# A change to a kernel

A Trainium2 kernel in raw Bass for eight cores. Each change is traced through the code before it is run; then its result is given, and at the end why.

## The inputs

From the reference program:

~~~python
kernel_name = 'mk_seq_preln_d1_jaxref_2048_6dfbfe'
def setup_inputs(seed: int = 0):
    np.random.seed(seed)
    _w = jnp.asarray
    def _L0_attn_setup():
        import jax, jax.numpy as jnp
        import numpy as np
        IN_FEATURES = 2048
        HEAD_NUM = 64
        D = IN_FEATURES // HEAD_NUM
        SCALE = float(np.sqrt(D))
        key = jax.random.key(seed)
        ks = jax.random.split(key, 9)
        F = IN_FEATURES
        x = jax.random.normal(ks[0], (4, 1024, F), dtype=jnp.float32)
        w = lambda k: jax.random.normal(k, (F, F), dtype=jnp.float32) * 0.02
        b = lambda k: jax.random.normal(k, (F,), dtype=jnp.float32) * 0.01
        return {'x': x, 'Wq': w(ks[1]), 'bq': b(ks[2]), 'Wk': w(ks[3]), 'bk': b(ks[4]), 'Wv': w(ks[5]), 'bv': b(ks[6]), 'Wo': w(ks[7]), 'bo': b(ks[8])}
    _L0_attn_in = _L0_attn_setup()
    def _L0_ffn_setup():
        import jax, jax.numpy as jnp
        import numpy as np
        DIM = 2048
        HID = 5632
        ZERO_POINT = 128.0
        def _qlinear(x, wq, scale):
            W = (wq.astype(jnp.float32) - ZERO_POINT) * scale[:, None]
            return jnp.einsum('bsd,hd->bsh', x, W)
        key = jax.random.key(seed)
        ks = jax.random.split(key, 7)
        B, S = (4, 2048)
        sg = jax.random.uniform(ks[1], (HID,)) * (0.02 / np.sqrt(DIM)) + 0.0001
        su = jax.random.uniform(ks[3], (HID,)) * (0.02 / np.sqrt(DIM)) + 0.0001
        sd = jax.random.uniform(ks[5], (DIM,)) * (0.02 / np.sqrt(HID)) + 0.0001
        return {'x': jax.random.normal(ks[0], (B, S, DIM), dtype=jnp.float32), 'wq_gate': jax.random.randint(ks[2], (HID, DIM), 0, 256, dtype=jnp.int32), 's_gate': sg, 'wq_up': jax.random.randint(ks[4], (HID, DIM), 0, 256, dtype=jnp.int32), 's_up': su, 'wq_down': jax.random.randint(ks[6], (DIM, HID), 0, 256, dtype=jnp.int32), 's_down': sd}
    _L0_ffn_in = _L0_ffn_setup()
    _d = {
        "L0_attn_x": _L0_attn_in["x"],
        "L0_attn_Wq": _L0_attn_in["Wq"],
        "L0_attn_bq": _L0_attn_in["bq"],
        "L0_attn_Wk": _L0_attn_in["Wk"],
        "L0_attn_bk": _L0_attn_in["bk"],
        "L0_attn_Wv": _L0_attn_in["Wv"],
        "L0_attn_bv": _L0_attn_in["bv"],
        "L0_attn_Wo": _L0_attn_in["Wo"],
        "L0_attn_bo": _L0_attn_in["bo"],
        "L0_ffn_wq_gate": _L0_ffn_in["wq_gate"],
        "L0_ffn_s_gate": _L0_ffn_in["s_gate"],
        "L0_ffn_wq_up": _L0_ffn_in["wq_up"],
        "L0_ffn_s_up": _L0_ffn_in["s_up"],
        "L0_ffn_wq_down": _L0_ffn_in["wq_down"],
        "L0_ffn_s_down": _L0_ffn_in["s_down"],
    }
    _x0 = _d["L0_attn_x"]
    _d["L0_attn_x"] = jax.random.normal(jax.random.fold_in(jax.random.key(seed), 1), (2, 4096, 2048), dtype=_x0.dtype)
    del _x0
    return _d
~~~

## The kernel

This version passes the check below. Parts that the changes do not touch are left out, as marked.

~~~python
import math
import numpy as np
import concourse.bass as bass
import concourse.mybir as mybir
from concourse.bass_utils import run_bass_kernel_spmd
F32 = mybir.dt.float32
BF16 = mybir.dt.bfloat16
I32 = mybir.dt.int32
AF = mybir.ActivationFunctionType
ALU = mybir.AluOpType
AX = mybir.AxisListType
D = 2048
HID = 5632
NH = 32
NP = 16
TB = 4096
TO = 1024
INVS = 1.0 / math.sqrt(32.0)
EPS = 1e-5
NHC = 44
GRP = 8
NB = 32 * NP
# ... lines 23 to 37 left out
VORD = [[i for part in ORDER0 for (w, i, _) in part if w == "v"]] + \
       [[i for (w, i, _) in ORDER1 if w == "v"]] * (NP - 1)
# ... lines 40 to 45 left out
for _p in range(NP):
# ... lines 47 to 54 left out
EV0 = [0]
for (_, _w, _) in GR:
    EV0.append(EV0[-1] + EVAC[_w])
NG = len(GR)
# ... lines 59 to 61 left out
def target(b):
# ... lines 63 to 65 left out
    if w == NP - 1:
        return (NP - 1) * PER - LATE + min(LATE, 10 * (x + 1))
    return w * PER - LATE + (PER * (x + 1) + 31) // 32
def ends(order, done_by, slots):
    out = [[] for _ in range(slots)]
    done = x = 0
    for (p, w, i, sides) in order:
        for k in range(SIZE[w]):
            for (s, j) in sides:
                if s == k:
                    done += 1
                    while done_by(x) < done:
                        x += 1
                    out[x].append((p,) + side(j))
            done += 1
            while done_by(x) < done:
# ... lines 82 to 84 left out
def quota0(tt):
    if tt < 4:
        return 0
    g = tt // 4 - 1
    return sum(matmuls(o) for o in ORDER0[:g]) + (matmuls(ORDER0[g]) * (tt % 4 + 1) + 3) // 4
ENDS = ends([(p, w, i, s) for p in range(1, NP) for (w, i, s) in ORDER1], target, NB)
ENDS0 = ends([(0, w, i, s) for o in ORDER0[:7] for (w, i, s) in o], quota0, 32)
assert all(b % 32 <= 30 for b in range(NB) for g in ENDS[b] if g[1] == "t")
LASTG = [GIX[(p, w, i)] for p in range(NP) for (w, i) in (("q", 1), ("k", 7), ("v", 7))]
GROUPS = [list(range(g0, min(g0 + GRP, NHC))) for g0 in range(0, NHC, GRP)]
def build():
    nc = bass.Bass("TRN2", target_bir_lowering=False)
    xb = nc.dram_tensor("xb", [TB, D], F32, kind="ExternalInput")
    wq = nc.dram_tensor("wq", [16, 128, D], F32, kind="ExternalInput")
    wk = nc.dram_tensor("wk", [16, 128, D], F32, kind="ExternalInput")
    wv = nc.dram_tensor("wv", [16, 128, D], F32, kind="ExternalInput")
    wo = nc.dram_tensor("wo", [4, 128, 16 * 512], F32, kind="ExternalInput")
    bq = nc.dram_tensor("bq", [D], F32, kind="ExternalInput")
    bk = nc.dram_tensor("bk", [D], F32, kind="ExternalInput")
    bv = nc.dram_tensor("bv", [D], F32, kind="ExternalInput")
    bo = nc.dram_tensor("bo", [D], F32, kind="ExternalInput")
    wg = nc.dram_tensor("wg", [NHC, D, 128], I32, kind="ExternalInput")
    wu = nc.dram_tensor("wu", [NHC, D, 128], I32, kind="ExternalInput")
    wd = nc.dram_tensor("wd", [NHC, 128, D], I32, kind="ExternalInput")
    sg = nc.dram_tensor("sg", [HID], F32, kind="ExternalInput")
    su = nc.dram_tensor("su", [HID], F32, kind="ExternalInput")
    sd = nc.dram_tensor("sd", [D], F32, kind="ExternalInput")
# ... lines 112 to 117 stand in the diff
        a = off[0] if at is None else at
        t = nc.alloc_sbuf_tensor_at(name, shape, dtype, offset=a)
        if at is None:
            per = mybir.dt.size(dtype)
            for s in shape[1:]:
                per *= s
            off[0] = a + ((per + 31) // 32) * 32
        return t
    identb = alloc("identb", [128, 128], BF16)
    identf = alloc("identf", [128, 128], F32)
    swapf = alloc("swapf", [128, 128], F32)
    onesd = alloc("onesd", [128, 128], BF16)
    biasB = [alloc("biasB0", [128, 2], F32), alloc("biasB1", [128, 2], F32)]
    bqs = alloc("bqs", [128, 16], F32)
    bks = alloc("bks", [128, 16], F32)
    bvs = alloc("bvs", [128, 16], F32)
    kqm = alloc("kqm", [128, 12], F32)
    kmx = alloc("kmx", [128, 2], F32)
    qmx = alloc("qmx", [128, 2], F32)
    nprod = alloc("nprod", [128, 2], F32)
    nbig = alloc("nbig", [128, 2], F32)
    nlog = alloc("nlog", [128, 2], F32)
    nroot = alloc("nroot", [128, 2], F32)
    stat = [alloc("stat0", [128, 24], F32), alloc("stat1", [128, 24], F32)]
# ... lines 142 to 147 stand in the diff
    epst = alloc("epst", [128, 1], F32)
    n128 = alloc("n128", [128, 1], F32)
    neg1 = alloc("neg1", [128, 1], F32)
    P_END = off[0]
    R1 = ((P_END + 63) // 64) * 64
    R2 = R1 + 32768
    R3 = R2 + 32768
    FL = R3 + 65536
    lnxT = alloc("lnxT", [128, 16 * TB], BF16, at=R1)
    off[0] = FL
    kk, vv, qq, pt, wb = [None] * 2, [None] * 2, [None] * 2, [None] * 2, [None] * 2
    VC = 64 + 32 * 192
    kk[0] = alloc("kk0", [128, TB], BF16)
    vv[0] = alloc("vv0", [128, VC], BF16)
    wb[0] = alloc("wb0", [128, D], BF16)
# ... lines 163 to 165 left out
    qq[0] = [alloc("qq00", [128, TO], BF16), alloc("qq01", [128, TO], BF16)]
    LA = off[0]
    kk[1] = alloc("kk1", [128, TB], BF16)
    pt[0] = alloc("pt0", [128, 2 * TO], BF16)
    pt[1] = alloc("pt1", [128, 2 * TO], BF16)
    vv[1] = alloc("vv1", [128, VC], BF16)
    qq[1] = [alloc("qq10", [128, TO], BF16), alloc("qq11", [128, TO], BF16)]
    LB = off[0]
    avs = alloc("avs", [128, TO], F32)
    rcp = alloc("rcp", [128, 512], F32)
    fst = alloc("fst", [128, TO], BF16)
    assert off[0] <= 229344, off[0]
    xst = [alloc("xst%d" % i, [128, D], F32, at=LA + 8192 * i) for i in range(3)]
    lnst = [alloc("lnst%d" % i, [128, D], BF16, at=LA + 24576 + 4096 * i) for i in range(2)]
    assert LA + 32768 <= LB
# ... lines 181 to 213 stand in the diff
    kq4 = kqm[:, 8:12].rearrange("p (h g) -> p h g", g=2)
    def weight(p, w):
        n = 3 * p + "qkv".index(w)
        return (wb[0], wb[1], wv0)[n] if n < 3 else wb[(n - 3) % 2]
    def wload(p, w):
        n = 3 * p + "qkv".index(w)
        return d_w[n % 3], 16 * (n // 3 + 1)
    from contextlib import ExitStack
    ctx = ExitStack()
    def sem(name):
        return ctx.enter_context(nc.semaphore(name))
    g_set, g_ident, d_rows, p_rows, a_cols = (sem(n) for n in ("g_set", "g_ident", "d_rows", "p_rows", "a_cols"))
    d_x = [sem("d_x0"), sem("d_x1"), sem("d_x2")]
    v_st, v_ag, a_lnv, a_rs, v_nm, a_ln = (sem(n) for n in ("v_st", "v_ag", "a_lnv", "a_rs", "v_nm", "a_ln"))
    p_lt, v_lt, a_lt = sem("p_lt"), sem("v_lt"), sem("a_lt")
    d_w = [sem("d_w0"), sem("d_w1"), sem("d_w2")]
    p_mm, v_ev, g_sq, g_one = sem("p_mm"), sem("v_ev"), sem("g_sq"), sem("g_one")
    d_v = [sem("d_v0"), sem("d_v1")]
# ... lines 232 to 243 stand in the diff
        def turn_values(p, g):
            n, s = GIX[(p, "v", g)], VORD[p].index(g) % 2
            e.wait_ge(v_ev, EV0[n + 1])
            if g == VORD[p][0]:
                e.wait_ge(g_one, min(p, 1) + 1)
            e.dma_start_transpose(out=vch[p % 2][:, 4 * g:4 * g + 4, 0:128],
                                  in_=vts[s][:, :]).then_inc(d_v[s], 16)
        turned = 0
        for g in range(32):
            if g >= 3:
                e.wait_ge(a_ln, g - 2)
            e.dma_start(out=xst[g % 3][:, :], in_=xb[g * 128:(g + 1) * 128, :]).then_inc(d_x[g % 3], 16)
            if g >= 11 and g % 4 == 3:
                turn_values(0, turned)
                turned += 1
        for g in range(turned, 8):
            turn_values(0, g)
        for w in range(NP):
            if w >= 1:
                for g in VORD[w][4:]:
                    turn_values(w, g)
                e.wait_ge(v_fn, 8 * w)
                e.dma_start(out=featd[w - 1], in_=fst[:, :]).then_inc(d_f, 16)
            if w + 1 < NP:
                for g in VORD[w + 1][:4]:
# ... lines 269 to 283 stand in the diff
                        in_=wg[hc].rearrange("(c p) x -> p c x", p=128)).then_inc(d_g[hc % 2], 16)
# ... lines 285 to 296 stand in the diff
    def gpsimd(e):
        def load_weight(p, w):
            n = 3 * p + "qkv".index(w)
            if n >= 3:
                e.wait_ge(p_mm, LASTG[n - 2 if n >= 5 else n - 3] + 1)
            e.dma_start(out=weight(p, w)[:, :], in_=WT[w][p]).then_inc(wload(p, w)[0], 16)
        def square(p, x):
            i = NORM0[x]
            if i < 8:
                e.wait_ge(v_ev, EV0[GIX[(p, "k", i % 4 + 4)] + 1])
                src_ = kk[p % 2][:, (i // 4) * 2048 + (i % 4) * 512:(i // 4) * 2048 + (i % 4 + 1) * 512]
            else:
                e.wait_ge(v_ev, EV0[GIX[(p, "q", i % 2)] + 1])
                src_ = qq[p % 2][(i - 8) // 2][:, (i % 2) * 512:(i % 2 + 1) * 512]
            if x >= 2:
                e.wait_ge(p_mm, GIX[(p, "n", NORM0[x - 2])] + 1)
            elif p >= 1:
                e.wait_ge(p_mm, GIX[(p - 1, "n", NORM0[x + 10])] + 1)
            e.tensor_tensor(out=sq[x % 2][:, :], in0=src_, in1=src_, op=ALU.mult).then_inc(g_sq, 1)
        for t_, val in ((identb[:, :], 0.0), (identf[:, :], 0.0), (swapf[:, :], 0.0),
                        (epst[:, :], EPS), (n128[:, :], -128.0), (neg1[:, :], -1.0),
# ... lines 318 to 320 left out
        for dst, src in ((ldst[0:16, 0:128], bq), (ldst[32:48, 0:128], bk), (ldst[64:80, 0:128], bv),
                         (lds2[0:44, 0:128], sg), (lds2[64:108, 0:128], su)):
            e.dma_start(out=dst, in_=src.ap().rearrange("(a c) -> a c", c=128)).then_inc(d_rows, 16)
        e.affine_select(out=identb[:, :], in_=identb[:, :], compare_op=ALU.not_equal, fill=1.0,
# ... lines 325 to 337 left out
            e.wait_ge(g_set, 10 + r // 32)
        e.memset(vv[0][:, :], 1.0).then_inc(g_one, 1)
        load_weight(1, "q")
        for x in range(12):
            square(0, x)
        load_weight(1, "k")
        e.wait_ge(p_lt, 64)
        e.memset(vv[1][:, :], 1.0).then_inc(g_one, 1)
        for p in range(1, NP):
            load_weight(p, "v")
            for x in range(10):
                square(p, x)
            if p + 1 < NP:
                load_weight(p + 1, "q")
            for x in range(10, 12):
# ... lines 353 to 388 stand in the diff
        def empty(p, w, i):
            n = GIX[(p, w, i)]
            ps = bkf(BANK[n])
            e.wait_ge(p_mm, n + 1)
            if w == "q":
                for h in range(2):
                    for r in (0, 64):
                        e.tensor_scalar(out=qq[p % 2][h][r:r + 64, i * 512:(i + 1) * 512],
                                        in0=ps[h * 64:(h + 1) * 64, :],
                                        scalar1=bqs[h * 64:(h + 1) * 64, p:p + 1], scalar2=INVS,
                                        op0=ALU.add, op1=ALU.mult).then_inc(v_ev, 1)
            elif w == "k":
                for h in range(2):
                    e.tensor_scalar(out=half(p, h, i), in0=ps[h * 64:(h + 1) * 64, :],
                                    scalar1=bks[h * 64:(h + 1) * 64, p:p + 1], scalar2=None,
                                    op0=ALU.add).then_inc(v_ev, 1)
            elif w == "v":
                s, k = VORD[p].index(i) % 2, 4 * p + VORD[p].index(i) // 2
                if k >= 1:
                    e.wait_ge(d_v[s], 16 * k)
                e.tensor_scalar(out=vts[s][:, :], in0=ps, scalar1=bvs[:, p:p + 1], scalar2=None,
                                op0=ALU.add).then_inc(v_ev, 1)
            elif w == "n":
                if i == NORM0[0] and p >= 1:
                    e.wait_ge(v_mx, 2 * p)
                e.reduce_max(out=kqm[:, i:i + 1], in_=ps, axis=AX.X).then_inc(v_ev, 1)
                if i == NORM0[11]:
                    e.wait_ge(v_ev, EV0[n + 1])
# ... lines 417 to 421 left out
                    if p >= 1:
                        e.wait_ge(v_ev, EV0[GIX[(p - 1, "t", 0)] + 1])
                    e.tensor_tensor(out=nprod[:, :], in0=kmx[:, :], in1=qmx[:, :],
                                    op=ALU.mult).then_inc(v_pr, 1)
            else:
# ... lines 427 to 429 left out
                e.tensor_tensor(out=nbig[:, :], in0=ps[:, 0:2], in1=nprod[:, :],
                                op=ALU.max).then_inc(v_ev, 1)
        for s in range(34):
            if s < 32:
# ... lines 434 to 436 left out
                for i in range(4):
                    e.bn_stats(out=stat[s % 2][:, 6 * i:6 * i + 6],
# ... lines 439 to 443 left out
                e.bn_aggr(out=mv[s % 2][:, :], in_=stat[s % 2][:, :]).then_inc(v_ag, 1)
            if 1 <= s <= 32:
# ... lines 446 to 450 left out
                e.scalar_tensor_tensor(out=negmr[g % 2][:, :], in0=mv[g % 2][:, 0:1], scalar=-1.0,
                                       in1=rstd[g % 2][:, :], op0=ALU.mult,
                                       op1=ALU.mult).then_inc(v_nm, 1)
            if s >= 2:
                g = s - 2
                e.wait_ge(p_lt, 2 * g + 1)
                e.tensor_copy(out=lnx4[:, 0:8, g * 128:(g + 1) * 128],
                              in_=bkb(2 * (g % 2)).rearrange("p (c t) -> p c t", t=128)).then_inc(v_lt, 1)
# ... lines 459 to 465 left out
        def copy_out(d):
            e.wait_ge(p_av, 16 * (d + 1))
            if d >= 1:
                e.wait_ge(v_fn, 4 * d)
            e.tensor_copy(out=avs[:, :], in_=bkf(4, 2)).then_inc(v_av, 1)
        def divide(d, k):
# ... lines 472 to 475 left out
            e.wait_ge(v_av, d + 1)
            if x >= 2:
                e.wait_ge(v_fn, x - 1)
            e.reciprocal(out=r, in_=avs[n0:n0 + 64, c:c + 256]).then_inc(v_rc, 1)
            e.wait_ge(v_rc, x + 1)
            if p == NP - 1:
                dst = featsT[f0:f0 + 64, p * TO + c:p * TO + c + 256]
            else:
                dst = fst[f0:f0 + 64, c:c + 256]
                if p >= 1:
                    e.wait_ge(d_f, 16 * p)
            e.tensor_tensor(out=dst, in0=avs[f0:f0 + 64, c:c + 256], in1=r,
                            op=ALU.mult).then_inc(v_fn, 1)
        for b in range(NB):
            w, x = b // 32, b % 32
            if b >= 16 and b % 16 == 0:
                copy_out(b // 16 - 1)
            for (p, kind, i) in ENDS[b]:
# ... lines 494 to 536 stand in the diff
                e.wait_ge(p_u, hc + 1)
                e.wait_ge(a_si, hc + 1)
                e.scalar_tensor_tensor(out=gub[:, jj * 1024:(jj + 1) * 1024], in0=bkf(2, 2),
                                       scalar=suc[:, hc:hc + 1], in1=gsil[:, :], op0=ALU.mult,
                                       op1=ALU.mult).then_inc(v_gu, 1)
            for it in range(16):
                qt, fh = it // 2, it % 2
                r = res[:, qt * D + fh * 1024:qt * D + (fh + 1) * 1024]
                e.wait_ge(p_d, gi * 16 + it + 1)
                if gi >= 1:
                    e.wait_ge(v_d, (gi - 1) * 16 + it + 1)
# ... lines 548 to 564 stand in the diff
                e.wait_ge(a_nr, p)
            e.activation(out=nlog[:, :], in_=nbig[:, :], func=AF.Ln, bias=0.0,
                         scale=1.0).then_inc(a_nl, 1)
            e.wait_ge(a_nl, p + 1)
            if p >= 1:
                e.wait_ge(a_bb, p)
            e.activation(out=nroot[:, :], in_=nlog[:, :], func=AF.Exp, bias=0.0,
                         scale=0.5).then_inc(a_nr, 1)
            e.wait_ge(a_nr, p + 1)
            if p >= 2:
                e.wait_ge(a_ex, 64 * (p - 1))
            e.activation(out=biasB[p % 2][:, :], in_=nroot[:, :], func=AF.Identity, bias=neg1[:, :],
                         scale=-1.0).then_inc(a_bb, 1)
        e.wait_ge(p_rows, 2)
        e.activation(out=bqs[:, :], in_=bkf(0)[:, 0:16], func=AF.Copy, bias=0.0,
                     scale=INVS).then_inc(a_cols, 1)
        for dst, src in ((bks, bkf(0)[:, 32:48]), (bvs, bkf(0)[:, 64:80]), (sgc, bkf(2)[:, 0:NHC]),
                         (suc, bkf(2)[:, 64:64 + NHC])):
            e.copy(out=dst[:, :], in_=src).then_inc(a_cols, 1)
        e.wait_ge(a_cols, 5)
        e.wait_ge(g_set, 8)
        for s in range(34):
            if s < 32:
# ... lines 588 to 590 left out
                e.activation(out=lnv[s % 2][:, :], in_=mv[s % 2][:, 1:2], func=AF.Ln, bias=epst[:, :],
                             scale=1.0).then_inc(a_lnv, 1)
# ... lines 593 to 596 left out
                e.activation(out=rstd[s % 2][:, :], in_=lnv[s % 2][:, :], func=AF.Exp, bias=0.0,
                             scale=-0.5).then_inc(a_rs, 1)
            if 1 <= s <= 32:
# ... lines 600 to 604 left out
                e.activation(out=lnst[g % 2][:, :], in_=xst[g % 3][:, :], func=AF.Identity,
                             bias=negmr[g % 2][:, :], scale=rstd[g % 2][:, :]).then_inc(a_ln, 1)
            if s >= 2:
                g = s - 2
                e.wait_ge(p_lt, 2 * g + 2)
                e.copy(out=lnx4[:, 8:16, g * 128:(g + 1) * 128],
                       in_=bkb(2 * (g % 2) + 1).rearrange("p (c t) -> p c t", t=128)).then_inc(a_lt, 1)
        bias(0)
        for b in range(NB):
            w, x = b // 32, b % 32
            if x == 0:
                e.wait_ge(a_bb, w + 1)
            for qh in range(2):
                i = 2 * b + qh
                e.wait_ge(p_qk, i + 1)
                if b >= 2:
                    e.wait_ge(p_av, b - 1)
                e.activation(out=pt[b % 2][:, qh * TO:(qh + 1) * TO], in_=bkf(2 * qh, 2), func=AF.Exp,
# ... lines 623 to 648 stand in the diff
            e.activation(out=gsil[:, :], in_=bkf(0, 2), func=AF.Silu, bias=0.0,
                         scale=sgc[:, hc:hc + 1]).then_inc(a_si, 1)
    def tensor(e):
        e.wait_ge(g_ident, 2)
        e.wait_ge(d_rows, 80)
        e.transpose(bkf(0)[:, 0:128], ldst[:, :], identf[:, :]).then_inc(p_rows, 1)
        e.transpose(bkf(2)[:, 0:128], lds2[:, :], identf[:, :]).then_inc(p_rows, 1)
        def group(p, w, i):
            n = GIX[(p, w, i)]
            if PREV[n] is not None:
                e.wait_ge(v_ev, EV0[PREV[n] + 1])
            return bkf(BANK[n])
        def norm(p, i):
            x = NORM0.index(i)
# ... lines 663 to 666 left out
            e.matmul(ps, onesd[:, :], sq[x % 2][:, :], start=True, stop=True).then_inc(p_mm, 1)
        def swap(p):
# ... lines 669 to 672 left out
            e.matmul(ps[:, 0:2], swapf[:, :], nprod[:, :], start=True, stop=True).then_inc(p_mm, 1)
        def produce(p, order):
            for (w, i, sides) in order:
                if w == "t":
                    swap(p)
                    yield
                    continue
# ... lines 680 to 686 left out
                for fi in range(16):
                    for (step, s) in sides:
                        if step == fi and s == "t":
                            swap(p)
                            yield
                        elif step == fi:
                            norm(p, s)
                            yield
                    m = e.matmul(ps, wt[:, fi * 128:(fi + 1) * 128],
                                 lnxT[:, fi * TB + i * 512:fi * TB + (i + 1) * 512],
                                 start=(fi == 0), stop=(fi == 15))
                    if fi == 15:
                        m.then_inc(p_mm, 1)
                    yield
        def produce_all():
            for p in range(1, NP):
# ... lines 703 to 707 left out
        for tt in range(32):
            e.wait_ge(a_ln, tt + 1)
            if tt == 0:
                e.wait_ge(a_cols, 5)
            if tt >= 2:
                e.wait_ge(v_lt, tt - 1)
                e.wait_ge(a_lt, tt - 1)
            for hf in range(2):
                for j in range(8):
                    fi = 8 * hf + j
                    t = e.transpose(bkb(2 * (tt % 2) + hf)[:, j * 128:(j + 1) * 128],
                                    lnst[tt % 2][:, fi * 128:(fi + 1) * 128], identb[:, :])
                t.then_inc(p_lt, 1)
            if tt >= 4:
                g, k = tt // 4 - 1, tt % 4
                if k == 0:
                    part = produce(0, ORDER0[g])
                go(part, quota0(tt) - quota0(tt - 1))
        go(produce(0, ORDER0[7]), matmuls(ORDER0[7]))
        def scores(b):
# ... lines 728 to 732 left out
            if x == 0:
                e.wait_ge(v_ev, EV0[GIX[(w, "k", 7)] + 1])
                e.wait_ge(v_ev, EV0[GIX[(w, "q", 1)] + 1])
            for qh in range(2):
                if b >= 1:
                    e.wait_ge(a_ex, 2 * (b - 1) + qh + 1)
                for th in range(2):
                    r = 64 * th
                    c = h * 2048 + j * 128
                    t = e.matmul(bkf(2 * qh + th), kk[w % 2][r:r + 64, c:c + 128],
# ... lines 743 to 745 left out
        def weighted(b):
            w, x = b // 32, b % 32
            h, j = x // 16, x % 16
            e.wait_ge(a_ex, 2 * b + 2)
            if h == 0 and j % 4 == 0:
                for g in (j // 4, 4 + j // 4):
                    k = VORD[w].index(g)
                    e.wait_ge(d_v[k % 2], 16 * (4 * w + k // 2 + 1))
            if j == 0 and b >= 16:
                e.wait_ge(v_av, b // 16)
            for th in range(2):
                c = 192 * (j + 16 * th) + 128 * h
                for qh in range(2):
                    t = e.matmul(bkf(4 + qh), vv[w % 2][:, c:c + 128],
                                 pt[b % 2][:, qh * TO + th * 512:qh * TO + (th + 1) * 512],
                                 start=(j == 0 and th == 0), stop=(j == 15 and th == 1))
            t.then_inc(p_av, 1)
        part = produce_all()
        for b in range(NB):
            scores(b)
            if b >= 1:
# ... lines 767 to 828 stand in the diff
                        t = e.matmul(bkf(pb + nh),
                                     gub[:, jj * 1024 + qt * 128:jj * 1024 + (qt + 1) * 128],
                                     wdb[:, c0:c0 + 512], start=(jj == 0), stop=(jj == len(grp) - 1))
                t.then_inc(p_d, 1)
    with nc.Block() as blk:
        blk.sync(sync)
        blk.gpsimd(gpsimd)
        blk.vector(vector)
        blk.scalar(scalar)
        blk.tensor(tensor)
    ctx.close()
    return nc
def prep_inputs(L0_attn_x, L0_attn_Wq, L0_attn_bq, L0_attn_Wk, L0_attn_bk,
                L0_attn_Wv, L0_attn_bv, L0_attn_Wo, L0_attn_bo,
# ... lines 843 to 849 left out
    shared = {
        "wq": slab16(L0_attn_Wq), "wk": slab16(L0_attn_Wk), "wv": slab16(L0_attn_Wv),
        "wo": c(wo_.transpose(2, 1, 0, 3).reshape(4, 128, 16 * 512)),
# ... lines 853 to 856 left out
        "wg": c(np.asarray(L0_ffn_wq_gate, np.int32).T.reshape(D, NHC, 128).transpose(1, 0, 2)),
        "wu": c(np.asarray(L0_ffn_wq_up, np.int32).T.reshape(D, NHC, 128).transpose(1, 0, 2)),
        "wd": c(np.asarray(L0_ffn_wq_down, np.int32).T.reshape(NHC, 128, D)),
# ... lines 860 to 864 left out
    for core in range(8):
        b, q = core // 4, core % 4
        m = dict(shared)
        m["xb"] = c(np.roll(x[b], -TO * q, axis=0))
        in_maps.append(m)
    return in_maps
def kernel(**inputs):
    in_maps = prep_inputs(**inputs)
    nc = build()
    res = run_bass_kernel_spmd(nc, in_maps, core_ids=list(range(8)))
    outs = [np.asarray(res.results[i]["out"], dtype=np.float32) for i in range(8)]
    return np.concatenate(outs, axis=0).reshape(2, TB, D)
~~~

## The check

Each version is built for the chip and then run in the instruction-level simulator with its race detector on. The run must end, and the outputs must be finite and agree with the reference within bounds. A version can fail by a data race, a semaphore race, a deadlock, NaN or inf, wrong values, a read of memory that it has not written, or a refusal by the build. The simulator fills memory that was never written with NaN and refuses most reads of bytes that still belong to an earlier tile.

## Change 1, to the kernel above

~~~diff
--- before.py
+++ after.py
@@ -112,6 +112,7 @@
     out = nc.dram_tensor("out", [TO, D], F32, kind="ExternalOutput")
     WT = {"q": wq, "k": wk, "v": wv}
     featd = nc.dram_tensor("featd", [NP, 128, TO], BF16)
+    wob = nc.dram_tensor("wob", [4, 128, 16 * 512], BF16)
     PB = 16512
     off = [PB]
     def alloc(name, shape, dtype, at=None):
@@ -142,6 +143,7 @@
     mv = [alloc("mv0", [128, 2], F32), alloc("mv1", [128, 2], F32)]
     rstd = [alloc("rstd0", [128, 1], F32), alloc("rstd1", [128, 1], F32)]
     negmr = [alloc("negmr0", [128, 1], F32), alloc("negmr1", [128, 1], F32)]
+    nmean = [alloc("nmean0", [128, 1], F32), alloc("nmean1", [128, 1], F32)]
     lnv = [alloc("lnv0", [128, 1], F32), alloc("lnv1", [128, 1], F32)]
     sgc = alloc("sgc", [128, NHC], F32)
     suc = alloc("suc", [128, NHC], F32)
@@ -181,33 +183,37 @@
     wv0 = alloc("wv0", [128, D], BF16, at=LB)
     ldst = alloc("ldst", [128, 128], F32, at=LB + 4096)
     lds2 = alloc("lds2", [128, 128], F32, at=LB + 4096 + 512)
+    G1 = FL
     featsT = alloc("featsT", [128, 16 * TO], BF16, at=R2)
     res = alloc("res", [128, 8 * D], F32, at=R3)
     owbf = [alloc("owbf0", [128, 16 * 512], BF16, at=R1),
             alloc("owbf1", [128, 16 * 512], BF16, at=R1 + 16384),
-            alloc("owbf2", [128, 16 * 512], BF16, at=FL),
-            alloc("owbf3", [128, 16 * 512], BF16, at=FL + 40960)]
-    bob = alloc("bob", [128, D], F32, at=FL + 16384)
-    assert FL + 24576 <= LA
-    ln2xT = alloc("ln2xT", [128, 16 * TO], BF16, at=R1)
-    gub = alloc("gub", [128, GRP * TO], BF16, at=R2)
-    ln2st = alloc("ln2st", [128, 4 * D], BF16, at=R2 + 16384)
-    wdbA = alloc("wdbA", [128, 4 * D], BF16, at=R2 + 16384)
-    wgi = [alloc("wgi0", [128, D], I32, at=FL),
-           alloc("wgi1", [128, D], I32, at=FL + 8192)]
-    wui = [alloc("wui0", [128, D], I32, at=FL + 16384),
-           alloc("wui1", [128, D], I32, at=FL + 24576)]
-    wdi = alloc("wdi", [128, D], I32, at=FL + 32768)
-    wgb = alloc("wgb", [128, D], BF16, at=FL + 40960)
-    wub = alloc("wub", [128, D], BF16, at=FL + 45056)
-    wdbB = alloc("wdbB", [128, 4 * D], BF16, at=FL + 49152)
-    sdb = alloc("sdb", [128, D], F32, at=FL + 65536)
-    gsil = alloc("gsil", [128, TO], BF16, at=FL + 73728)
+            alloc("owbf2", [128, 16 * 512], BF16, at=G1),
+            alloc("owbf3", [128, 16 * 512], BF16, at=G1 + 16384)]
+    ln2xT = alloc("ln2xT", [128, 16 * TO], BF16, at=R2)
+    ln2st = [alloc("ln2st0", [128, D], BF16, at=LA + 24576),
+             alloc("ln2st1", [128, D], BF16, at=LA + 28672)]
+    bob = alloc("bob", [128, D], F32, at=LB)
+    gub = alloc("gub", [128, GRP * TO], BF16, at=R1)
+    wdbA = alloc("wdbA", [128, 4 * D], BF16, at=R1 + 16384)
+    wdbB = alloc("wdbB", [128, 4 * D], BF16, at=G1)
+    sdb = alloc("sdb", [128, D], F32, at=G1 + 16384)
+    wdi = alloc("wdi", [128, D], I32, at=G1 + 24576)
+    gsil = alloc("gsil", [128, TO], BF16, at=G1 + 32768)
+    wgi = [alloc("wgi0", [128, D], I32, at=LA),
+           alloc("wgi1", [128, D], I32, at=LA + 24576)]
+    wui = [alloc("wui0", [128, D], I32, at=LA + 8192),
+           alloc("wui1", [128, D], I32, at=LB)]
+    wgb = alloc("wgb", [128, D], BF16, at=LA + 16384)
+    wub = alloc("wub", [128, D], BF16, at=LA + 20480)
+    assert G1 + 34816 <= LA and LA + 32768 <= LB and LB + 8192 <= 229344
     PSA = nc.alloc_psum_tensor("PSA", [128, 4096], F32)
     def bkf(b, n=1):
         return PSA[:, b * 512:(b + n) * 512]
     def bkb(b, n=1):
         return PSA[:, b * 512:(b + n) * 512].bitcast(BF16)
+    ln2x3 = ln2xT.ap().rearrange("p (c t) -> p c t", t=TO)
+    fts3 = featsT.ap().rearrange("p (a t) -> p a t", t=TO)
     lnx4 = lnxT.ap().rearrange("p (c t) -> p c t", t=TB)
     vch = [t[:, 64:VC].rearrange("p (c x) -> p c x", x=192) for t in vv]
     kq8 = kqm[:, 0:8].rearrange("p (h g) -> p h g", g=4)
@@ -232,12 +238,14 @@
     v_mx, v_pr, a_nl, a_nr, a_bb = (sem(n) for n in ("v_mx", "v_pr", "a_nl", "a_nr", "a_bb"))
     p_qk, a_ex, p_av, v_av, v_rc, v_fn, d_f, d_ft = (
         sem(n) for n in ("p_qk", "a_ex", "p_av", "v_av", "v_rc", "v_fn", "d_f", "d_ft"))
-    d_res, d_bo, v_bo, p_o, v_o = (sem(n) for n in ("d_res", "d_bo", "v_bo", "p_o", "v_o"))
+    d_wc, d_bo, v_bo, p_o, v_o = (sem(n) for n in ("d_wc", "d_bo", "v_bo", "p_o", "v_o"))
+    d_res = [sem("d_res%d" % i) for i in range(8)]
     d_wo = [sem("d_wo%d" % i) for i in range(4)]
-    w_st, w_ag, b_lnv, b_rs, w_nm, b_ln, p_l2, v_l2 = (
-        sem(n) for n in ("w_st", "w_ag", "b_lnv", "b_rs", "w_nm", "b_ln", "p_l2", "v_l2"))
-    d_sd = sem("d_sd")
+    w_st, w_ag, w_nm, b_lnv, b_rs, b_sh, b_ln, p_l2, v_l2, b_l2 = (
+        sem(n) for n in ("w_st", "w_ag", "w_nm", "b_lnv", "b_rs", "b_sh", "b_ln", "p_l2", "v_l2", "b_l2"))
+    d_sd, d_dn = sem("d_sd"), sem("d_dn")
     d_g = [sem("d_g0"), sem("d_g1")]
+    d_u = [sem("d_u0"), sem("d_u1")]
     a_gw, a_uw, v_dw, p_g, p_u, a_si, v_gu, p_d, v_d, d_out = (
         sem(n) for n in ("a_gw", "a_uw", "v_dw", "p_g", "p_u", "a_si", "v_gu", "p_d", "v_d", "d_out"))
     def sync(e):
@@ -269,15 +277,24 @@
                     turn_values(w + 1, g)
         e.wait_ge(p_mm, NG)
         e.wait_ge(v_ev, EV0[NG])
+        e.wait_ge(p_av, 32 * (NP - 1))
+        for s in range(2):
+            e.wait_ge(d_v[s], 16 * 4 * NP)
+        e.wait_ge(d_f, 16 * (NP - 1))
+        e.dma_start(out=fts3[:, 0:NP - 1, :],
+                    in_=featd.ap().rearrange("a p t -> p a t")[:, 0:NP - 1, :]).then_inc(d_ft, 16)
+        e.wait_ge(d_wc, 64)
+        for f in range(4):
+            e.dma_start(out=owbf[f][:, :], in_=wob[f]).then_inc(d_wo[f], 16)
         for i in range(8):
             e.dma_start(out=res[:, i * D:(i + 1) * D],
-                        in_=xb[i * 128:(i + 1) * 128, :]).then_inc(d_res, 16)
-        e.wait_ge(d_f, 16 * (NP - 1))
-        for p in range(NP - 1):
-            e.dma_start(out=featsT[:, p * TO:(p + 1) * TO], in_=featd[p]).then_inc(d_ft, 16)
-        e.wait_ge(p_o, 32)
-        e.wait_ge(v_bo, 8)
+                        in_=xb[i * 128:(i + 1) * 128, :]).then_inc(d_res[i], 16)
+        e.wait_ge(p_av, NB)
+        e.wait_ge(a_ex, 2 * NB)
         for hc in range(NHC):
+            if hc == 1:
+                e.wait_ge(p_l2, 16)
+                e.wait_ge(v_bo, 8)
             if hc >= 2:
                 e.wait_ge(a_gw, hc - 1)
             e.dma_start(out=wgi[hc % 2].ap().rearrange("p (c x) -> p c x", x=128),
@@ -285,12 +302,14 @@
             if hc >= 2:
                 e.wait_ge(a_uw, hc - 1)
             e.dma_start(out=wui[hc % 2].ap().rearrange("p (c x) -> p c x", x=128),
-                        in_=wu[hc].rearrange("(c p) x -> p c x", p=128)).then_inc(d_g[hc % 2], 16)
+                        in_=wu[hc].rearrange("(c p) x -> p c x", p=128)).then_inc(d_u[hc % 2], 16)
+            if hc == 0:
+                e.wait_ge(p_o, 32)
             if hc >= 1:
                 e.wait_ge(v_dw, hc)
-            e.dma_start(out=wdi[:, :], in_=wd[hc][:, :]).then_inc(d_g[hc % 2], 16)
-        e.wait_ge(v_d, 16 * len(GROUPS))
+            e.dma_start(out=wdi[:, :], in_=wd[hc][:, :]).then_inc(d_dn, 16)
         for i in range(8):
+            e.wait_ge(v_d, 16 * (len(GROUPS) - 1) + 2 * i + 2)
             e.dma_start(out=out[i * 128:(i + 1) * 128, :],
                         in_=res[:, i * D:(i + 1) * D]).then_inc(d_out, 16)
         e.wait_ge(d_out, 128)
@@ -353,36 +372,17 @@
                 square(p, x)
             if p + 1 < NP:
                 load_weight(p + 1, "k")
-        e.wait_ge(p_mm, NG)
-        e.wait_ge(v_ev, EV0[NG])
-        e.wait_ge(p_av, 32 * (NP - 1))
+            if p <= 4:
+                e.dma_start(out=wob[p - 1].rearrange("p (a b) -> p a b", b=D),
+                            in_=wo[p - 1].rearrange("p (a b) -> p a b", b=D)).then_inc(d_wc, 16)
+        e.wait_ge(v_fn, 4 * NH)
+        e.wait_ge(d_f, 16 * (NP - 1))
         e.dma_start(out=bob[:, :],
                     in_=bo.ap().unsqueeze(0).partition_broadcast(128)).then_inc(d_bo, 16)
-        def load_wo(f):
-            e.dma_start(out=owbf[f].ap().rearrange("p (a b) -> p a b", b=D),
-                        in_=wo[f].rearrange("p (a b) -> p a b", b=D)).then_inc(d_wo[f], 16)
-        for f in range(3):
-            load_wo(f)
-        e.wait_ge(p_av, NB)
-        load_wo(3)
-        e.wait_ge(v_bo, 8)
-        e.wait_ge(v_o, 32)
+        e.wait_ge(p_o, 32)
         e.dma_start(out=sdb[:, :],
                     in_=sd.ap().unsqueeze(0).partition_broadcast(128)).then_inc(d_sd, 16)
     def vector(e):
-        def ln_stats(src, st, ag, nm, g):
-            if g >= 1:
-                e.wait_ge(nm, g)
-            for i in range(4):
-                e.bn_stats(out=stat[0][:, 6 * i:6 * i + 6],
-                           in_=src[:, 512 * i:512 * (i + 1)]).then_inc(st, 1)
-            e.wait_ge(st, 4 * (g + 1))
-            e.bn_aggr(out=mv[0][:, :], in_=stat[0][:, :]).then_inc(ag, 1)
-        def ln_shift(rs, ag, nm, g):
-            e.wait_ge(rs, g + 1)
-            e.wait_ge(ag, g + 1)
-            e.scalar_tensor_tensor(out=negmr[0][:, :], in0=mv[0][:, 0:1], scalar=-1.0,
-                                   in1=rstd[0][:, :], op0=ALU.mult, op1=ALU.mult).then_inc(nm, 1)
         def half(p, h, g):
             r, c = (g // 4) * 64, h * 2048 + (g % 4) * 512
             return kk[p % 2][r:r + 64, c:c + 512]
@@ -494,43 +494,55 @@
                 empty(p, kind, i)
             if b >= 16 and 1 <= b % 16 <= 4:
                 divide(b // 16 - 1, b % 16 - 1)
-            if w == NP - 1 and 22 <= x < 30:
-                i = x - 22
-                if i == 0:
-                    e.wait_ge(d_res, 128)
-                    e.wait_ge(d_bo, 16)
-                e.tensor_add(res[:, i * D:(i + 1) * D], res[:, i * D:(i + 1) * D],
-                             bob[:, :]).then_inc(v_bo, 1)
         copy_out(NH - 1)
         for k in range(4):
             divide(NH - 1, k)
-        for fob in range(4):
-            for qt in range(8):
-                i = fob * 8 + qt
+        def add_bias(qt):
+            e.wait_ge(d_res[qt], 16)
+            e.tensor_add(res[:, qt * D:(qt + 1) * D], res[:, qt * D:(qt + 1) * D],
+                         bob[:, :]).then_inc(v_bo, 1)
+        def keep2(qt):
+            e.wait_ge(p_l2, 2 * qt + 1)
+            e.tensor_copy(out=ln2x3[:, 0:8, qt * 128:(qt + 1) * 128],
+                          in_=bkb(6).rearrange("p (c t) -> p c t", t=128)).then_inc(v_l2, 1)
+        e.wait_ge(d_bo, 16)
+        add_bias(0)
+        for qt in range(8):
+            s = qt % 2
+            e.wait_ge(v_bo, qt + 1)
+            for fob in range(4):
                 r = res[:, qt * D + fob * 512:qt * D + (fob + 1) * 512]
-                e.wait_ge(p_o, i + 1)
-                e.wait_ge(v_bo, 8)
-                e.scalar_tensor_tensor(out=r, in0=bkf(qt % 2), scalar=0.0, in1=r, op0=ALU.add,
+                e.wait_ge(p_o, 4 * qt + fob + 1)
+                e.scalar_tensor_tensor(out=r, in0=bkf(fob), scalar=0.0, in1=r, op0=ALU.add,
                                        op1=ALU.add).then_inc(v_o, 1)
-        e.wait_ge(v_o, 32)
-        for tt in range(8):
-            b4 = tt // 4
-            ln_stats(res[:, tt * D:(tt + 1) * D], w_st, w_ag, w_nm, tt)
-            ln_shift(b_rs, w_ag, w_nm, tt)
-            if tt % 4 == 3:
-                for fi in range(16):
-                    e.wait_ge(p_l2, b4 * 16 + fi + 1)
-                    e.tensor_copy(out=ln2xT[:, fi * 1024 + b4 * 512:fi * 1024 + (b4 + 1) * 512],
-                                  in_=bkb(4 + fi % 2)[:, 0:512]).then_inc(v_l2, 1)
+                if qt >= 2 and fob == 0:
+                    e.wait_ge(w_ag, qt - 1)
+                e.wait_ge(v_o, 4 * qt + fob + 1)
+                e.bn_stats(out=stat[s][:, 6 * fob:6 * fob + 6], in_=r).then_inc(w_st, 1)
+            e.wait_ge(w_st, 4 * (qt + 1))
+            if qt >= 2:
+                e.wait_ge(b_lnv, qt - 1)
+                e.wait_ge(w_nm, qt - 1)
+            e.bn_aggr(out=mv[s][:, :], in_=stat[s][:, :]).then_inc(w_ag, 1)
+            e.wait_ge(w_ag, qt + 1)
+            if qt >= 2:
+                e.wait_ge(b_sh, qt - 1)
+            e.tensor_scalar(out=nmean[s][:, :], in0=mv[s][:, 0:1], scalar1=-1.0, scalar2=None,
+                            op0=ALU.mult).then_inc(w_nm, 1)
+            if qt + 1 < 8:
+                add_bias(qt + 1)
+            if qt >= 1:
+                keep2(qt - 1)
+        keep2(7)
         e.wait_ge(d_sd, 16)
         for gi, grp in enumerate(GROUPS):
             for jj, hc in enumerate(grp):
                 wslot = (jj % 4) * D
-                e.wait_ge(d_g[hc % 2], 48 * (hc // 2 + 1))
+                e.wait_ge(d_dn, 16 * (hc + 1))
                 if gi >= 1:
                     e.wait_ge(p_d, 16 * gi)
                 else:
-                    e.wait_ge(p_l2, 32)
+                    e.wait_ge(p_o, 32)
                 e.scalar_tensor_tensor(out=(wdbA if jj < 4 else wdbB)[:, wslot:wslot + D],
                                        in0=wdi[:, :], scalar=-128.0, in1=sdb[:, :], op0=ALU.add,
                                        op1=ALU.mult).then_inc(v_dw, 1)
@@ -548,17 +560,6 @@
                 e.scalar_tensor_tensor(out=r, in0=bkf(4 if it % 2 == 0 else 6, 2), scalar=0.0,
                                        in1=r, op0=ALU.add, op1=ALU.add).then_inc(v_d, 1)
     def scalar(e):
-        def ln_dev(ag, lnv_s, rs, done, g):
-            e.wait_ge(ag, g + 1)
-            if g >= 1:
-                e.wait_ge(rs, g)
-            e.activation(out=lnv[0][:, :], in_=mv[0][:, 1:2], func=AF.Ln, bias=epst[:, :],
-                         scale=1.0).then_inc(lnv_s, 1)
-            e.wait_ge(lnv_s, g + 1)
-            if g >= 1:
-                e.wait_ge(done, g)
-            e.activation(out=rstd[0][:, :], in_=lnv[0][:, :], func=AF.Exp, bias=0.0,
-                         scale=-0.5).then_inc(rs, 1)
         def bias(p):
             e.wait_ge(v_ev, EV0[GIX[(p, "t", 0)] + 1])
             if p >= 1:
@@ -623,26 +624,53 @@
                              bias=biasB[w % 2][:, x // 16:x // 16 + 1], scale=1.0).then_inc(a_ex, 1)
             if x == 31 and w + 1 < NP:
                 bias(w + 1)
-        for tt in range(8):
-            ln_dev(w_ag, b_lnv, b_rs, b_ln, tt)
-            e.wait_ge(w_nm, tt + 1)
-            e.wait_ge(b_rs, tt + 1)
-            if tt >= 4:
-                e.wait_ge(p_l2, 16)
-            e.activation(out=ln2st[:, (tt % 4) * D:(tt % 4 + 1) * D],
-                         in_=res[:, tt * D:(tt + 1) * D], func=AF.Identity, bias=negmr[0][:, :],
-                         scale=rstd[0][:, :]).then_inc(b_ln, 1)
-        e.wait_ge(p_o, 32)
-        for hc in range(NHC):
-            e.wait_ge(d_g[hc % 2], 48 * (hc // 2 + 1))
+        def gate_weight(hc):
+            e.wait_ge(d_g[hc % 2], 16 * (hc // 2 + 1))
             if hc >= 1:
                 e.wait_ge(p_g, hc)
             e.activation(out=wgb[:, :], in_=wgi[hc % 2][:, :], func=AF.Identity, bias=n128[:, :],
                          scale=1.0).then_inc(a_gw, 1)
+        def up_weight(hc):
+            e.wait_ge(d_u[hc % 2], 16 * (hc // 2 + 1))
             if hc >= 1:
                 e.wait_ge(p_u, hc)
             e.activation(out=wub[:, :], in_=wui[hc % 2][:, :], func=AF.Identity, bias=n128[:, :],
                          scale=1.0).then_inc(a_uw, 1)
+        def keep2(qt):
+            e.wait_ge(p_l2, 2 * qt + 2)
+            e.copy(out=ln2x3[:, 8:16, qt * 128:(qt + 1) * 128],
+                   in_=bkb(7).rearrange("p (c t) -> p c t", t=128)).then_inc(b_l2, 1)
+        for qt in range(8):
+            s = qt % 2
+            e.wait_ge(w_ag, qt + 1)
+            if qt >= 2:
+                e.wait_ge(b_rs, qt - 1)
+            e.activation(out=lnv[s][:, :], in_=mv[s][:, 1:2], func=AF.Ln, bias=epst[:, :],
+                         scale=1.0).then_inc(b_lnv, 1)
+            e.wait_ge(b_lnv, qt + 1)
+            if qt >= 2:
+                e.wait_ge(b_ln, qt - 1)
+            e.activation(out=rstd[s][:, :], in_=lnv[s][:, :], func=AF.Exp, bias=0.0,
+                         scale=-0.5).then_inc(b_rs, 1)
+            e.wait_ge(b_rs, qt + 1)
+            e.wait_ge(w_nm, qt + 1)
+            e.activation(out=negmr[s][:, :], in_=nmean[s][:, :], func=AF.Identity, bias=0.0,
+                         scale=rstd[s][:, :]).then_inc(b_sh, 1)
+            e.wait_ge(b_sh, qt + 1)
+            if qt >= 2:
+                e.wait_ge(p_l2, 2 * (qt - 1))
+            e.activation(out=ln2st[s][:, :], in_=res[:, qt * D:(qt + 1) * D], func=AF.Identity,
+                         bias=negmr[s][:, :], scale=rstd[s][:, :]).then_inc(b_ln, 1)
+            if qt >= 1:
+                keep2(qt - 1)
+            if qt == 3:
+                gate_weight(0)
+                up_weight(0)
+        keep2(7)
+        for hc in range(NHC):
+            if hc >= 1:
+                gate_weight(hc)
+                up_weight(hc)
             e.wait_ge(p_g, hc + 1)
             if hc >= 1:
                 e.wait_ge(v_gu, hc)
@@ -767,62 +795,84 @@
                 weighted(b - 1)
             go(part, target(b) - (target(b - 1) if b >= 1 else 0))
         weighted(NB - 1)
-        e.wait_ge(d_ft, 16 * (NP - 1))
-        e.wait_ge(v_fn, 4 * NH)
+        def project(qt, fob, fi):
+            return e.matmul(bkf(fob), featsT[:, fi * TO + qt * 128:fi * TO + (qt + 1) * 128],
+                            owbf[fob][:, fi * 512:(fi + 1) * 512], start=(fi == 0), stop=(fi == 15))
+        def turn2(qt):
+            e.wait_ge(b_ln, qt + 1)
+            if qt >= 1:
+                e.wait_ge(v_l2, qt)
+                e.wait_ge(b_l2, qt)
+            for hf in range(2):
+                for j in range(8):
+                    fi = 8 * hf + j
+                    t = e.transpose(bkb(6 + hf)[:, j * 128:(j + 1) * 128],
+                                    ln2st[qt % 2][:, fi * 128:(fi + 1) * 128], identb[:, :])
+                t.then_inc(p_l2, 1)
+        e.wait_ge(d_ft, 16)
+        e.wait_ge(a_ex, 2 * NB)
+        e.wait_ge(v_ev, EV0[NG])
+        for fi in range(15):
+            for fob in range(4):
+                if fi == 0:
+                    e.wait_ge(d_wo[fob], 16)
+                project(0, fob, fi)
+        e.wait_ge(v_fn, 4 * (NH - 1) + 1)
         for fob in range(4):
-            e.wait_ge(d_wo[fob], 16)
-            for qt in range(8):
-                i = fob * 8 + qt
-                if i >= 2:
-                    e.wait_ge(v_o, i - 1)
+            project(0, fob, 15).then_inc(p_o, 1)
+        for qt in range(1, 8):
+            e.wait_ge(v_fn, 4 * (NH - 1) + qt // 2 + 1)
+            for fob in range(4):
+                e.wait_ge(v_o, 4 * (qt - 1) + fob + 1)
                 for fi in range(16):
-                    t = e.matmul(bkf(qt % 2),
-                                 featsT[:, fi * 1024 + qt * 128:fi * 1024 + (qt + 1) * 128],
-                                 owbf[fob][:, fi * 512:(fi + 1) * 512],
-                                 start=(fi == 0), stop=(fi == 15))
+                    t = project(qt, fob, fi)
                 t.then_inc(p_o, 1)
-        e.wait_ge(v_av, NH)
-        for b4 in range(2):
+            turn2(qt - 1)
+        def gate(hc, nh):
             for fi in range(16):
-                i = b4 * 16 + fi
-                if fi == 0:
-                    e.wait_ge(b_ln, 4 * (b4 + 1))
-                if i >= 2:
-                    e.wait_ge(v_l2, i - 1)
-                for j in range(4):
-                    t = e.transpose(bkb(4 + fi % 2)[:, j * 128:(j + 1) * 128],
-                                    ln2st[:, j * D + fi * 128:j * D + (fi + 1) * 128], identb[:, :])
-                t.then_inc(p_l2, 1)
-        e.wait_ge(v_l2, 32)
+                t = e.matmul(bkf(nh), wgb[:, fi * 128:(fi + 1) * 128],
+                             ln2xT[:, fi * TO + nh * 512:fi * TO + (nh + 1) * 512],
+                             start=(fi == 0), stop=(fi == 15))
+            return t
+        def up(hc, nh):
+            for fi in range(16):
+                t = e.matmul(bkf(2 + nh), wub[:, fi * 128:(fi + 1) * 128],
+                             ln2xT[:, fi * TO + nh * 512:fi * TO + (nh + 1) * 512],
+                             start=(fi == 0), stop=(fi == 15))
+            return t
         e.wait_ge(v_o, 32)
+        e.wait_ge(v_l2, 4)
+        e.wait_ge(b_l2, 4)
+        e.wait_ge(a_gw, 1)
+        gate(0, 0)
+        e.wait_ge(a_uw, 1)
+        up(0, 0)
+        turn2(7)
+        e.wait_ge(v_l2, 8)
+        e.wait_ge(b_l2, 8)
+        gate(0, 1).then_inc(p_g, 1)
+        up(0, 1).then_inc(p_u, 1)
         for gi, grp in enumerate(GROUPS):
             for jj, hc in enumerate(grp):
+                if hc == 0:
+                    continue
                 e.wait_ge(a_gw, hc + 1)
-                if hc >= 1:
-                    e.wait_ge(a_si, hc)
-                for fi in range(16):
-                    for nh in range(2):
-                        c0 = fi * 1024 + nh * 512
-                        t = e.matmul(bkf(nh), wgb[:, fi * 128:(fi + 1) * 128], ln2xT[:, c0:c0 + 512],
-                                     start=(fi == 0), stop=(fi == 15))
-                t.then_inc(p_g, 1)
+                e.wait_ge(a_si, hc)
+                gate(hc, 0)
+                gate(hc, 1).then_inc(p_g, 1)
                 e.wait_ge(a_uw, hc + 1)
-                if hc >= 1:
-                    e.wait_ge(v_gu, hc)
-                for fi in range(16):
-                    for nh in range(2):
-                        c0 = fi * 1024 + nh * 512
-                        t = e.matmul(bkf(2 + nh), wub[:, fi * 128:(fi + 1) * 128],
-                                     ln2xT[:, c0:c0 + 512], start=(fi == 0), stop=(fi == 15))
-                t.then_inc(p_u, 1)
-            e.wait_ge(v_gu, grp[-1] + 1)
-            e.wait_ge(v_dw, grp[-1] + 1)
+                e.wait_ge(v_gu, hc)
+                up(hc, 0)
+                up(hc, 1).then_inc(p_u, 1)
             for it in range(16):
                 qt, fh = it // 2, it % 2
                 pb = 4 if it % 2 == 0 else 6
                 if gi * 16 + it >= 2:
                     e.wait_ge(v_d, gi * 16 + it - 1)
                 for jj in range(len(grp)):
+                    if it == 0:
+                        e.wait_ge(v_gu, grp[jj] + 1)
+                        e.wait_ge(v_dw, grp[jj] + 1)
                     wdb = wdbA if jj < 4 else wdbB
                     for nh in range(2):
                         c0 = (jj % 4) * D + fh * 1024 + nh * 512
~~~

### Trace

1. The diff in order:
   - DRAM `wob` is added, and `nmean` adds 64 bytes.
   - The tail buffers move: `owbf2/3` to G1=FL, `ln2xT` onto `featsT` at R2, `gub`/`wdbA` to R1, `ln2st`, `wgi`, `wui`, `wgb`, `wub` into LA, `bob`/`wui1` to LB.
   - Semaphores: `d_res` becomes eight; `d_wc`, `d_u`, `d_dn`, `b_sh`, `b_l2` are new.
   - sync: feats in one DMA, `wob` loads, per-slice `res`, reordered weight loads and output.
   - gpsimd: `wo` cast to `wob`, later `bob` and `sdb`.
   - vector, scalar: fused bias, projection drain and LN2 per `qt`.
   - tensor: projection in banks 0-3, `turn2` in 6 and 7, gate/up split by half.

2. Space. The constants sum to 3040 bytes from 16512, giving P_END=19552, R1=19584, R2=52352, R3=85120, FL=150656. kk0 8192, vv0 12416, wb0 4096 and qq0 4096 make 28800. Lines 163-165 are left out; they must hold wb1 (4096), `vts` and `sq`. Two [128,512] BF16 each is what their use needs, so 8192 more: LA=FL+36992=187648. `G1 + 34816 <= LA` holds. kk1, pt, vv1 and qq1 add 32896: LB=220544. avs, rcp and fst end at 228736, as does LB+8192, under 229344. The asserts hold.

3. Are the old bytes under `owbf` dead when sync loads them? owbf0/1 lie on `lnxT`, whose readers end at `wait_ge(p_mm, NG)`. owbf2 covers kk0 and part of vv0; owbf3 covers the rest of vv0, wb0, wb1, `vts` and nearly all of `sq`. Pair 15 uses index 1, so kk0/vv0 are last read at block 479, covered by `p_av >= 480`. The `vts` readers are transposing DMAs: 8 per pair, 4 per slot, 64 per slot, so 16*4*16=1024 is the full count. `sq` is consumed by norm matmuls inside NG. All are dead.

4. `wob` is written by gpsimd for p=1..4, F32 to BF16. The Trainium skill ties a casting DMA to SWDGE, and gpsimd is that. Four DMAs make 64; `wait_ge(d_wc, 64)` is the whole count, so no partial fill can satisfy it. `featd` has 15 stores and `wait_ge(d_f, 240)` comes before its read. The destination `fts3[:, 0:15, :]` steps partitions only in dim 0.

5. Can PE project before feats 15 exist? `project(0, fob, fi)` for fi 0..14 reads only slices loaded by `d_ft`. fi=15 follows `v_fn >= 125`. divide(31,k) fills columns 256k to 256k+255, so qt=0,1 need 125, qt=2 needs 126, qt=7 needs 128: the formula `4*31 + qt//2 + 1` gives these. Banks 0-3 were read by the exps, covered by `a_ex >= 2*NB`; the groups' banks by `v_ev`. The four interleaved accumulations sit in four separate banks, so no start clears another's bits.

6. `ln2xT` shares every byte with `featsT`. Does `keep2` overwrite unread feats? keep2(qt) writes c*1024+qt*128 onward, 128 wide, for all c. project(qt) reads exactly fi*1024+qt*128. turn2(qt) is issued after project(qt+1), and matmuls complete in order, so `p_l2` at 2qt+1 follows all reads of block qt. Block 7 is turned after qt=7's matmuls. The aliasing is exact and safe.

7. Bank reuse. project(qt,fob) waits `v_o >= 4(qt-1)+fob+1`, the drain of the same bank. turn2(qt) waits `v_l2 >= qt` and `b_l2 >= qt`; vector reads bank 6 after 2qt+1, scalar bank 7 after 2qt+2. Eight 128-wide BF16 transposes fill 2048 bytes, one bank. The removed `v_av` wait guarded banks 4-5: `v_fn >= 125` comes after vector's own wait on `v_av >= 32`. The first down matmul also follows `v_l2`, `b_l2` at 8.

8. LN2 slots. At qt=0 vector waits `v_bo 1`, adds, waits `v_o`, runs bn_stats, waits `w_st 4`, aggregates, waits `w_ag 1`, writes nmean. Scalar: lnv, rstd, negmr=nmean*rstd, each behind its own semaphore, then ln2st. At qt=2, stat waits `w_ag 1`, mv waits `b_lnv 1` and `w_nm 1`, nmean waits `b_sh 1`, lnv waits `b_rs 1`, rstd and negmr wait `b_ln 1`, ln2st[0] waits `p_l2 2`. qt=7 follows the same rule with 6 and 12. Slots are guarded on both sides; the arithmetic equals -mean*rstd.

9. Is there a cycle? PE at qt=1 needs v_o 1..4, then b_ln 1; both come from qt=0 work only. Vector's keep2(0) sits after qt=1's drain, which PE supplies before turn2(0). Scalar's keep2(qt-1) follows b_ln(qt), and turn2(qt-1) needs only b_ln qt. At qt=3 scalar waits for `d_g[0]`, `d_u[0]`; sync issues both before its `wait_ge(p_o, 32)` and needs `p_av`, `a_ex` full. gpsimd's `bob` needs v_fn 128, from divides ahead of the `d_bo` wait. No cycle appears.

10. The tail's first buffers. wgi0 overlies kk1, wui0 overlies pt; both follow p_av 512 and a_ex 1024. wgb and wub overlie vv1; scalar writes them after `d_g`/`d_u`, inheriting p_av 512. ln2st overlies the end of vv1 and qq1; w_ag 1 descends from p_o, later than all weighted matmuls. bob overlies avs, rcp and fst: `v_fn 128` and d_f 240 cover them.

11. Second slots: wgi1 overlies ln2st, wui1 overlies bob. sync at hc=1 waits `p_l2 16` and `v_bo 8`, the last readers of each. wdi and sdb lie on owbf3, behind `p_o 32`. wdbA, wdbB and gub lie on owbf1, owbf2 and owbf0; vector waits p_o 32 in group 0. gsil starts at G1+32768, past owbf3, and is written only after p_g.

12. FFN loop. `gate(0, 0)` reads t<512, needing v_l2 and b_l2 at 4, and v_o 32 for banks 0-3. Half 1 waits for 8. p_g and p_u each rise once per hc. For hc=1: a_gw 2, a_si 1, a_uw 2, v_gu 1. hc=43 is alike. d_g per parity reaches 16*(hc//2+1), its next DMA issued only after `a_gw >= hc-1`. d_dn has one DMA in flight because of `v_dw >= hc`. Down waits per jj at it=0 reach the group's last. The Identity activation with scale pointer and 0.0 bias has legal SBUF operands.

13. Output: slice i needs down steps 2i and 2i+1 of the last group, `v_d >= 16*5+2i+2`; i=7 gives 96, the total. `res` reads by scalar precede the down updates through b_ln 8, turn2(7) and p_d.

14. Nothing found survives. The riskiest new access is keep2 writing `ln2xT` over live `featsT`, closed by turn2(qt-1) following project(qt) on PE and `wait_ge(p_l2, 2 * qt + 1)`. The remaining doubt lies in the unseen lines for `vts` and `sq` sizes and group banks. The forecast is a pass.

Verdict before the run: it passes the check (chance of passing: 88 in 100).

### Result

The version passed the check. It also gave the right result on a Trainium2 chip.

## Why change 1 passed

A near version failed with a data race:

~~~text
RaceCondition: Single-core race (core 0)
WRITE(bob_113) without proper synchronization with prior op READ(fst_95) that updates d_f to 240, but this WRITE only waited on d_f >= 224. Both are SDMA packets (numbered per (queue, engine) ring, over the whole run, in the order their producers registered them): prior is packets on HWDGE queue of SP (qSPDynamicHW) engines 0,1,2,3,4,5,6,7,8,9,10,11,12,13,14,15 (#174 on engine 0); current is packets on SWDGE queue 0 (qPoolDynamic) engines 0,1,2,3,4,5,6,7,8,9,10,11,12,13,14,15 (#57 on engine 0): different DMA queues, and nothing but a waited semaphore orders packets across queues. Remedy: wait  [cut]
[cut]
~~~

From that version to this one:

~~~diff
--- before.py
+++ after.py
@@ -377,4 +377,5 @@
                             in_=wo[p - 1].rearrange("p (a b) -> p a b", b=D)).then_inc(d_wc, 16)
         e.wait_ge(v_fn, 4 * NH)
+        e.wait_ge(d_f, 16 * (NP - 1))
         e.dma_start(out=bob[:, :],
                     in_=bo.ap().unsqueeze(0).partition_broadcast(128)).then_inc(d_bo, 16)
~~~

The easiest break is the new home of `bob`. `at=LB` puts its 8192 bytes over `avs`, `rcp` and `fst`, where the old `bob` sat at `FL + 16384`. `fst` is still read by the SP queue's last `featd[w - 1]` store, the one that takes `d_f` to 240. `e.wait_ge(v_fn, 4 * NH)` does not cover that read. `divide` waits `d_f` only when it writes `fst`, so the highest value it asks for is 16*14 = 224 at p=14; at p=15 its target is `featsT`. The line that closes the gap is `e.wait_ge(d_f, 16 * (NP - 1))`, which is 240.

The near version lacks exactly that line, and its message names WRITE(bob_113) against READ(fst_95), 240 needed and 224 waited. The deciding rule is in the message and agrees with the skill's DMA page: packets on different DMA queues are ordered only by a waited completion semaphore.

The other large reuse, `ln2xT` on `featsT`, holds because each `keep2` rewrites the 128-column slices that `project(qt)` read, and `turn2(qt-1)` is issued after `project(qt)`.

The trace in hindsight. Step 10 decided it, closing `bob` with `v_fn 128` and d_f 240, though step 14 ranked `keep2` as the riskier access. Step 9's "turn2(qt-1) needs only b_ln qt" is false: for qt >= 2 it also waits `v_l2` and `b_l2` at qt-1. Those come from `keep2(qt-2)`, which precedes it, so no cycle follows. Steps 2 and 3 inferred the sizes and places of `wb[1]`, `vts` and `sq`, step 5 the columns of `divide`, and steps 5 and 7 the group banks, all from left-out lines. The pass settles for this run that the build accepts the layout and that no race or hang was met there.

To carry over. When a buffer moves onto bytes that an outgoing DMA reads, check that the new writer waits for that DMA's own full completion count, including the last store, since a compute semaphore may carry only the previous store's count.
